# A change to a kernel

A Trainium2 kernel in Tile for eight cores. Each change is traced through the code before it is run; then its result is given, and at the end why.

## The inputs

From the reference program:

~~~python
kernel_name = 'mk_prb_d1_jaxref_r8_0e0523'
~~~

The reference program's inputs, by name, type and shape, before any split over the cores:

~~~text
L0_attn_x: bfloat16 [32, 256, 128]
L0_attn_Wq: bfloat16 [128, 128]
L0_attn_bq: bfloat16 [128]
L0_attn_Wk: bfloat16 [128, 128]
L0_attn_bk: bfloat16 [128]
L0_attn_Wv: bfloat16 [128, 128]
L0_attn_bv: bfloat16 [128]
L0_attn_Wl: bfloat16 [128, 128]
L0_attn_bl: bfloat16 [128]
L0_attn_Wo: bfloat16 [128, 128]
L0_attn_bo: bfloat16 [128]
L0_ffn_gate_w: bfloat16 [128, 8]
L0_ffn_gate_b: bfloat16 [8]
L0_ffn_w1: bfloat16 [8, 128, 512]
L0_ffn_b1: bfloat16 [8, 512]
L0_ffn_w2: bfloat16 [8, 512, 128]
L0_ffn_b2: bfloat16 [8, 128]
L0_ffn_ln_g: bfloat16 [128]
L0_ffn_ln_b: bfloat16 [128]
~~~

## The kernel

This version passes the check below. Lines that stand in the diff are not repeated here, as marked.

~~~python
import numpy as np
import concourse.bass as bass
from concourse import mybir
from concourse.libnrt import PhysicalAddress, get_dma_mask_from_physical, logical_to_physical_core_id
dt = mybir.dt
AF = mybir.ActivationFunctionType
ALU = mybir.AluOpType
AX = mybir.AxisListType
BF, F32, I32 = dt.bfloat16, dt.float32, dt.int32
SHARD = ("core_a", "core_b", "hbm")
NT = 8
NB = 4
NS = 23
CSH = 40.0
def input_shard_spec():
    return {"L0_attn_x": (SHARD, None, None)}
def bc(ap, axis, shape):
    return ap.unsqueeze(axis).to_broadcast(shape)
def kernel(tc, ins, outs):
    nc = tc.nc
    out = outs[0][:, :, :]
    g = {k.replace("L0_attn_", "").replace("L0_ffn_", ""): v[tuple(slice(None) for _ in v.shape)] for k, v in ins.items()}
    from contextlib import ExitStack
    with ExitStack() as es:
        sp = es.enter_context(tc.sbuf_pool(name="sb", bufs=1))
        rot = es.enter_context(tc.sbuf_pool(name="rot", bufs=3))
        ps_s = es.enter_context(tc.psum_pool(name="ps_s", bufs=2))
        ps_al = es.enter_context(tc.psum_pool(name="ps_al", bufs=1))
        ps_g = es.enter_context(tc.psum_pool(name="ps_g", bufs=1))
        ps_y = es.enter_context(tc.psum_pool(name="ps_y", bufs=1))
        dp = es.enter_context(tc.tile_pool(name="dp", bufs=1, space=bass.MemoryType.DRAM))
        def T(shape, dtype=F32, name=None):
            return sp.tile(shape, dtype, name=name)
        nc.scalar.preload_act_table_set("natural_log_exp_and_others")
        x_sb = T([128, NT, 128], BF, "x_sb")
        xv = g["x"].rearrange("b (p h) d -> p b h d", h=2)
        x4 = x_sb[:].rearrange("p (b h) d -> p b h d", h=2)
        wk = T([128, 128], BF, "wk"); wl = T([128, 128], BF, "wl"); wq = T([128, 128], BF, "wq")
        wv = T([128, 128], BF, "wv"); wo = T([128, 128], BF, "wo"); gw = T([128, 8], BF, "gw")
        bcol = T([128, 3], BF, "bcol")
        nc.sync.dma_start(out=x4[:, 0:1], in_=xv[:, 0:1])
        nc.sync.dma_start(out=wk[:], in_=g["Wk"])
        nc.sync.dma_start(out=wl[:], in_=g["Wl"])
        nc.sync.dma_start(out=wq[:], in_=g["Wq"])
        nc.sync.dma_start(out=bcol[:, 0:1], in_=g["bq"].unsqueeze(1))
        nc.sync.dma_start(out=wv[:], in_=g["Wv"])
        nc.sync.dma_start(out=x4[:, 1:4], in_=xv[:, 1:4])
        nc.sync.dma_start(out=gw[:], in_=g["gate_w"])
        gbb = T([128, 8], BF, "gbb")
        nc.sync.dma_start(out=gbb[:], in_=g["gate_b"].partition_broadcast(128))
        w1 = T([128, 8, 512], BF, "w1"); w1r = T([128, 8, 512], BF, "w1r"); w2 = T([128, 8, 4, 128], BF, "w2")
        nc.sync.dma_start(out=w1[:], in_=g["w1"].rearrange("e d f -> d e f"))
        nc.sync.dma_start(out=w1r[:], in_=g["w1"][:, 127, :].partition_broadcast(128))
        nc.sync.dma_start(out=bcol[:, 1:2], in_=g["bv"].unsqueeze(1))
        nc.sync.dma_start(out=bcol[:, 2:3], in_=g["bl"].unsqueeze(1))
        nc.sync.dma_start(out=wo[:], in_=g["Wo"])
        crow = T([1, 3, 128], BF, "crow")
# ... lines 58 to 63 stand in the diff
        nc.gpsimd.iota(iop[:], [[1, 128]], base=0, channel_multiplier=-1, allow_small_or_imprecise_dtypes=True)
        nc.vector.tensor_scalar(ident[:], iop[:], 0.0, None, op0=ALU.is_equal)
        utri = T([128, 128], BF, "utri")
        nc.vector.tensor_scalar(utri[:], iop[:], 0.0, None, op0=ALU.is_gt)
        ones = T([128, 128], BF, "ones")
        nc.vector.memset(ones[:], 1.0)
        iota8 = T([128, 8], F32, "iota8")
        nc.gpsimd.iota(iota8[:], [[1, 8]], base=0, channel_multiplier=0, allow_small_or_imprecise_dtypes=True)
        pcol = T([128, 1], I32, "pcol")
        nc.gpsimd.iota(pcol[:], [[0, 1]], base=0, channel_multiplier=1)
        pc2 = T([128, 1], I32, "pc2")
        nc.vector.tensor_scalar(pc2[:], pcol[:], 3, 3, op0=ALU.logical_shift_right, op1=ALU.bitwise_and)
        pc2f = T([128, 1], F32, "pc2f")
        nc.vector.tensor_copy(pc2f[:], pc2[:])
        msk = T([128, 4], F32, "msk"); mskb = T([128, 4], BF, "mskb")
        nc.vector.tensor_scalar(msk[:], iota8[:, 0:4], pc2f[:], None, op0=ALU.is_equal)
# ... lines 80 to 86 stand in the diff
        nc.vector.memset(epsc[:], 1e-5)
# ... lines 88 to 102 stand in the diff
            nc.vector.tensor_copy(xnT[:, t0 * 128:t1 * 128], p[:].rearrange("p a b -> p (a b)"))
        wT = T([128, 2, 128], BF, "wT")
        wkl = T([128, 2, 128], BF, "wkl")
        bqc = T([128, 1], F32, "bqc")
        bvb = T([128, 128], BF, "bvb")
# ... lines 108 to 154 stand in the diff
                    j = 2 * jp + jj
                    nc.tensor.matmul(s_ps[:, jj, kb * 256:kb * 256 + 256],
                                     lhsT=kz[32 * j:32 * j + 32, i, b * 256 + kb * 128:b * 256 + kb * 128 + 128],
                                     rhs=qT[32 * j:32 * j + 32, b * 256:b * 256 + 256], start=True, stop=True)
            P = rot.tile([128, 2, 512], BF, name="P", tag="P")
# ... lines 160 to 193 stand in the diff
        nc.vector.tensor_tensor(L8[:], bc(iota8[:], 2, [128, 8, 8]), bc(iota8[:], 1, [128, 8, 8]), op=ALU.is_ge)
        iot23 = T([1, NS], F32, "iot23")
        nc.gpsimd.iota(iot23[:], [[1, NS]], base=0, channel_multiplier=0, allow_small_or_imprecise_dtypes=True)
        stok = T([128, NS], F32, "stok"); sprob = T([128, NS], F32, "sprob"); stok_i = T([128, NS], I32, "stok_i")
        xsl = T([128, NS, 128], BF, "xsl")
        iof = T([128, 128], F32, "iof")
        nc.gpsimd.iota(iof[:], [[1, 128]], base=0, channel_multiplier=0, allow_small_or_imprecise_dtypes=True)
        iob = T([128, 128], BF, "iob")
        nc.vector.tensor_copy(iob[:], iof[:])
        t128 = T([128, 16], F32, "t128")
# ... lines 204 to 344 stand in the diff
                v = nc.tensor.value_load(eid_i[0:1, i:i + 1], min_val=0, max_val=7)
                for c in range(4):
                    nc.tensor.matmul(ye_ps[:, i - a, :], lhsT=hT[:, i, c * 128:c * 128 + 128],
                                     rhs=w2f[:, bass.ds(v * 512 + c * 128, 128)], start=(c == 0), stop=False)
                nc.tensor.matmul(ye_ps[:, i - a, :], lhsT=ones[:], rhs=b2f[:, bass.ds(v * 128, 128)], start=False, stop=True)
            nc.vector.tensor_copy(ye[:, a:z, :], ye_ps[:, 0:z - a, :])
        def combine(i, yy):
            cm = rot.tile([128, 1024], BF, name="cm", tag="cm")
            nc.vector.tensor_scalar(cm[:], iot_t[:], stok[:, i:i + 1], sprob[:, i:i + 1], op0=ALU.is_equal, op1=ALU.mult)
            for t in range(NT):
                nc.tensor.matmul(yy[t // 4][:, t % 4, :], lhsT=cm[:, t * 128:t * 128 + 128], rhs=ye[:, i, :],
                                 start=(i == 0 and t % 4 == 0), stop=(i == NS - 1), skip_group_check=True)
        zz = T([128, NT, 128], F32, "zz")
        gB = T([128, 128], F32, "gB"); cB = T([128, 128], F32, "cB")
        xc = T([128, NT, 128], F32, "xc")
        def consts():
            p0 = ps_g.tile([128, 8], F32, name="pbv", tag="g")
            nc.tensor.matmul(p0[:, 0:1], lhsT=wl[:], rhs=bcol[:, 1:2], start=True, stop=True)
            blf = T([128, 1], F32, "blf"); bvlc = T([128, 1], F32, "bvlc")
            nc.vector.tensor_copy(blf[:], bcol[:, 2:3])
            nc.vector.tensor_scalar(bvlc[:], p0[:, 0:1], blf[:], None, op0=ALU.add)
            nc.vector.tensor_scalar(bvb[:], ones[:], bvlc[:], None, op0=ALU.mult)
            p = ps_g.tile([128, 512], F32, name="pc", tag="g")
            nc.tensor.matmul(p[:, 0:128], lhsT=ones[0:1, :], rhs=crow[0:1, 2, :], start=True, stop=True)
            nc.tensor.matmul(p[:, 128:256], lhsT=bvb[:], rhs=wo[:], start=True, stop=False)
            nc.tensor.matmul(p[:, 128:256], lhsT=ones[0:1, :], rhs=crow[0:1, 0, :], start=False, stop=False)
            nc.tensor.matmul(p[:, 128:256], lhsT=ones[0:1, :], rhs=crow[0:1, 1, :], start=False, stop=True)
            nc.vector.tensor_copy(gB[:], p[:, 0:128])
            nc.vector.tensor_copy(cB[:], p[:, 128:256])
            nc.gpsimd.tensor_tensor(xc[:], x_sb[:], bc(cB[:], 1, [128, NT, 128]), op=ALU.add)
        st2 = T([128, NT, 6], F32, "st2"); mv2 = T([128, NT, 2], F32, "mv2")
        lv = T([128, NT], F32, "lv2"); rs = T([128, NT], F32, "rs2")
        zn = T([128, NT, 128], F32, "zn")
        def ffn_ln(yy):
            for t in range(NT):
                nc.vector.bn_stats(st2[:, t, :], yy[t // 4][:, t % 4, :])
                nc.vector.bn_aggr(mv2[:, t, :], st2[:, t, :])
            nc.scalar.activation(lv[:], mv2[:, :, 1], AF.Ln, bias=epsc[:])
            nc.scalar.activation(rs[:], lv[:], AF.Exp, scale=-0.5)
            for t in range(NT):
                nc.vector.tensor_scalar(zn[:, t, :], yy[t // 4][:, t % 4, :], mv2[:, t, 0:1], rs[:, t:t + 1],
                                        op0=ALU.subtract, op1=ALU.mult)
                if t % 2:
                    s2 = slice(t - 1, t + 1)
                    nc.gpsimd.tensor_tensor(zn[:, s2, :], zn[:, s2, :], bc(gB[:], 1, [128, 2, 128]), op=ALU.mult)
                    nc.gpsimd.tensor_tensor(zz[:, s2, :], zn[:, s2, :], xc[:, s2, :], op=ALU.add)
# ... lines 391 to 397 stand in the diff
            for h in range(2):
                nc.tensor.matmul(p[:, h * 128:h * 128 + 128], lhsT=attnT[:, b, h * 128:h * 128 + 128], rhs=wo[:], start=True, stop=True)
            nc.vector.tensor_tensor(mine[b][:], p[:, 0:256], zz[:, 2 * b:2 * b + 2, :].rearrange("p a d -> p (a d)"), op=ALU.add)
            for arm in tc.SwitchCoreId([mybir.EngineType.Pool], n=128):
                lg = arm.logical
                rank = lg % 8
                phys = [logical_to_physical_core_id(lg - rank + r, arm.node_id_4, trn_type="TRN2") for r in range(8)]
                masks = [get_dma_mask_from_physical(phys[r], phys[0]) for r in range(8)]
                if rank == 0:
                    if b == 0:
                        cc.wait_entry_barrier(synchronizes=[e[:] for e in every])
                    cc.wait_inc(cc.sems[b], sum(bin(m).count("1") for m in masks[1:]), acquire=[every[b][:]])
                else:
                    pa = PhysicalAddress.from_phys(phys[0])
                    cc.remote_dma(every[b][:, rank - 1, :], mine[b][:], remote_sem=cc.sems[b], pid=pa.pnc,
# ... lines 413 to 443 stand in the diff
~~~

## The check

Each version is built for the chip and then run in the instruction-level simulator with its race detector on. The run must end, and the outputs must be finite and agree with the reference within bounds. A version can fail by a data race, a semaphore race, a deadlock, NaN or inf, wrong values, a read of memory that it has not written, or a refusal by the build. The simulator fills memory that was never written with NaN and refuses most reads of bytes that still belong to an earlier tile. Tile gives a tile its slot at its first write; tiles of one tag take their slots in the order in which the code first writes them, while other ready work may be reordered; a deadlock over slots is found when the kernel is built.

## Change 1, to the kernel above

~~~diff
--- before.py
+++ after.py
@@ -58,6 +58,11 @@
         for i, n in enumerate(("bo", "ln_b", "ln_g")):
             nc.sync.dma_start(out=crow[:, i, :], in_=g[n].unsqueeze(0))
         b2p = T([128, 8, 128], BF, "b2p")
+        nc.vector.memset(b2p[:], 0.0)
+        nc.sync.dma_start(out=b2p[0:1], in_=g["b2"].unsqueeze(0))
+        xs = dp.tile([NT * 128, 128], BF, name="xs")
+        def load_w2():
+            nc.sync.dma_start(out=w2[:], in_=g["w2"].rearrange("e (c f) d -> f e c d", f=128))
         ident_np = np.eye(128, dtype=np.float32)
         ident = T([128, 128], BF, "ident")
         iop = T([128, 128], F32, "iop")
@@ -80,7 +85,6 @@
         nc.vector.tensor_scalar(mskb[:], iota8[:, 0:4], pc2f[:], None, op0=ALU.is_equal)
         pcolf = T([128, 1], F32, "pcolf")
         nc.vector.tensor_copy(pcolf[:], pcol[:])
-        xs = dp.tile([NT * 128, 128], BF, name="xs")
         st = T([128, NT, 6], F32, "st"); mv = T([128, NT, 2], F32, "mv")
         lnv = T([128, NT], F32, "lnv"); rstd = T([128, NT], F32, "rstd")
         epsc = T([128, 1], F32, "epsc")
@@ -88,15 +92,19 @@
         xn = T([128, NT, 128], BF, "xn")
         xnT = T([128, NT * 128], BF, "xnT")
         xT = T([128, NT * 128], BF, "xT")
-        def ln(t0, t1):
+        def stats(t0, t1):
             for t in range(t0, t1):
                 nc.vector.bn_stats(st[:, t, :], x_sb[:, t, :])
+            for t in range(t0, t1):
                 nc.vector.bn_aggr(mv[:, t, :], st[:, t, :])
+        def ln_rstd(t0, t1):
             nc.scalar.activation(lnv[:, t0:t1], mv[:, t0:t1, 1], AF.Ln, bias=epsc[:])
             nc.scalar.activation(rstd[:, t0:t1], lnv[:, t0:t1], AF.Exp, scale=-0.5)
+        def ln_x(eng, t0, t1):
             for t in range(t0, t1):
-                nc.vector.tensor_scalar(xn[:, t, :], x_sb[:, t, :], mv[:, t, 0:1], rstd[:, t:t + 1],
-                                        op0=ALU.subtract, op1=ALU.mult)
+                eng.tensor_scalar(xn[:, t, :], x_sb[:, t, :], mv[:, t, 0:1], rstd[:, t:t + 1],
+                                  op0=ALU.subtract, op1=ALU.mult)
+        def ln_t(t0, t1):
             p = ps_y.tile([128, t1 - t0, 128], BF, name="ptr", tag="y0")
             for t in range(t0, t1):
                 nc.tensor.transpose(p[:, t - t0, :], xn[:, t, :], ident[:])
@@ -108,47 +116,56 @@
         def wprep():
             p = ps_g.tile([128, 2, 128], BF, name="pw", tag="g")
             nc.tensor.transpose(p[:, 0, :], wk[:], ident[:])
+            nc.scalar.copy(wT[:, 0, :], p[:, 0, :])
+            nc.vector.tensor_copy(bqc[:], bcol[:, 0:1])
+            p2 = ps_al.tile([128, 256], F32, name="pw2", tag="al")
+            nc.tensor.matmul(p2[:, 0:128], lhsT=wT[:, 0, :], rhs=wl[:], start=True, stop=True)
+            nc.scalar.copy(wkl[:, 0, :], p2[:, 0:128])
+        def wprep_v():
+            p = ps_g.tile([128, 2, 128], BF, name="pwv", tag="g")
             nc.tensor.transpose(p[:, 1, :], wv[:], ident[:])
-            nc.scalar.copy(wT[:].rearrange("p a b -> p (a b)"), p[:].rearrange("p a b -> p (a b)"))
-            p2 = ps_g.tile([128, 512], F32, name="pw2", tag="g")
-            nc.tensor.matmul(p2[:, 0:128], lhsT=wT[:, 0, :], rhs=wl[:], start=True, stop=True)
+            nc.scalar.copy(wT[:, 1, :], p[:, 1, :])
+            p2 = ps_al.tile([128, 256], F32, name="pwv2", tag="al")
             nc.tensor.matmul(p2[:, 128:256], lhsT=wT[:, 1, :], rhs=wl[:], start=True, stop=True)
-            nc.scalar.copy(wkl[:].rearrange("p a b -> p (a b)"), p2[:, 0:256])
-            nc.vector.tensor_copy(bqc[:], bcol[:, 0:1])
+            nc.scalar.copy(wkl[:, 1, :], p2[:, 128:256])
         qT = T([128, NT * 128], BF, "qT")
         kT = T([128, NT * 128], BF, "kT")
         kz = T([128, 4, NT * 128], BF, "kz")
         vx = T([128, NT, 16, 9], BF, "vx")
         nc.gpsimd.memset(vx[:, :, :, 8:9], 1.0)
-        def proj(b0, b1):
-            c0, c1 = b0 * 256, b1 * 256
-            for b in range(b0, b1):
-                s, e = b * 256, b * 256 + 256
-                p = ps_y.tile([128, 512], F32, name="pq", tag="y1")
-                nc.tensor.matmul(p[:, 0:256], lhsT=wq[:], rhs=xnT[:, s:e], start=True, stop=True)
-                nc.tensor.matmul(p[:, 256:512], lhsT=wkl[:, 0, :], rhs=xnT[:, s:e], start=True, stop=True)
-                if b == 0:
-                    nc.scalar.copy(kT[:, s:e], p[:, 256:512])
-                    nc.vector.tensor_scalar(qT[:, s:e], p[:, 0:256], bqc[:], None, op0=ALU.add)
-                    for i in range(4):
-                        nc.vector.tensor_scalar(kz[:, i, s:e], kT[:, s:e], msk[:, i:i + 1], None, op0=ALU.mult)
-                else:
-                    nc.vector.tensor_copy(kT[:, s:e], p[:, 256:512])
-                    nc.vector.tensor_scalar(qT[:, s:e], p[:, 0:256], bqc[:], None, op0=ALU.add)
-                    nc.gpsimd.tensor_tensor(kz[:, :, s:e], bc(kT[:, s:e], 1, [128, 4, 256]), bc(mskb[:], 2, [128, 4, 256]),
-                                            op=ALU.mult)
-                pv = ps_y.tile([128, 512], F32, name="pv", tag="y1")
-                for h in range(2):
-                    t = 2 * b + h
-                    nc.tensor.matmul(pv[:, h * 128:h * 128 + 128], lhsT=xnT[:, t * 128:t * 128 + 128],
-                                     rhs=wkl[:, 1, :], start=True, stop=True)
-                nc.vector.tensor_copy(vx[:, 2 * b:2 * b + 2, :, 0:8].rearrange("p t h d -> p (t h) d"),
-                                      pv[:, 0:256].rearrange("p (a d) -> p a d", d=8))
+        def proj_qk(b):
+            s, e = b * 256, b * 256 + 256
+            p = ps_y.tile([128, 512], F32, name="pk", tag="y1")
+            p2 = p
+            if b == 0:
+                p2 = ps_y.tile([128, 512], F32, name="pq", tag="y0")
+            nc.tensor.matmul(p[:, 0:256], lhsT=wkl[:, 0, :], rhs=xnT[:, s:e], start=True, stop=True)
+            nc.tensor.matmul(p2[:, 256:512], lhsT=wq[:], rhs=xnT[:, s:e], start=True, stop=True)
+            if b == 0:
+                nc.scalar.activation(qT[:, s:e], p2[:, 256:512], AF.Identity, bias=bqc[:])
+                nc.vector.tensor_scalar(kz[:, 0, s:e], p[:, 0:256], msk[:, 0:1], None, op0=ALU.mult)
+                nc.scalar.copy(kT[:, s:e], p[:, 0:256])
+                for i in range(1, 4):
+                    nc.vector.tensor_scalar(kz[:, i, s:e], kT[:, s:e], msk[:, i:i + 1], None, op0=ALU.mult)
+            else:
+                nc.vector.tensor_copy(kT[:, s:e], p[:, 0:256])
+                nc.vector.tensor_scalar(qT[:, s:e], p[:, 256:512], bqc[:], None, op0=ALU.add)
+                for i in range(4):
+                    nc.vector.tensor_scalar(kz[:, i, s:e], kT[:, s:e], msk[:, i:i + 1], None, op0=ALU.mult)
+        def proj_v(b):
+            pv = ps_y.tile([128, 512], F32, name="pv", tag="y1")
+            for h in range(2):
+                t = 2 * b + h
+                nc.tensor.matmul(pv[:, h * 128:h * 128 + 128], lhsT=xnT[:, t * 128:t * 128 + 128],
+                                 rhs=wkl[:, 1, :], start=True, stop=True)
+            nc.vector.tensor_copy(vx[:, 2 * b:2 * b + 2, :, 0:8].rearrange("p t h d -> p (t h) d"),
+                                  pv[:, 0:256].rearrange("p (a d) -> p a d", d=8))
         attnT = T([128, NB, 256], BF, "attnT")
         scale = 1.0 / np.sqrt(8.0)
         cshc = T([128, 1], F32, "cshc")
         nc.vector.memset(cshc[:], -CSH)
-        def qk(b, jp, i):
+        def qk(b, u):
+            jp, i = u // 4, u % 4
             s_ps = ps_s.tile([128, 2, 512], F32, name="s_ps", tag="s")
             for kb in range(2):
                 for jj in range(2):
@@ -160,34 +177,38 @@
             nc.scalar.activation(P[:].rearrange("p a b -> p (a b)"), s_ps[:].rearrange("p a b -> p (a b)"),
                                  AF.Exp, scale=scale, bias=cshc[:])
             return P
-        def av(b, jp, i, P, o_ps):
+        def av(b, u, P, o_ps):
+            jp, i = u // 4, u % 4
             for jj in range(2):
                 h = 4 * (2 * jp + jj) + i
                 for qh in range(2):
                     for kb in range(2):
                         nc.tensor.matmul(o_ps[:, qh, h, :], lhsT=P[:, jj, kb * 256 + qh * 128:kb * 256 + qh * 128 + 128],
                                          rhs=vx[:, 2 * b + kb, h, :], start=(kb == 0), stop=(kb == 1))
+        o_sb = T([128, NB, 2, 128], BF, "o_sb")
         def norm(b, o_ps):
             r = rot.tile([128, 2, 16], F32, name="rcp", tag="rcp")
             nc.vector.reciprocal(r[:], o_ps[:, :, :, 8])
-            o = rot.tile([128, 2, 128], BF, name="o_sb", tag="o_sb")
-            nc.vector.tensor_tensor(o[:].rearrange("p t (h d) -> p (t h) d", d=8),
+            nc.vector.tensor_tensor(o_sb[:, b].rearrange("p t (h d) -> p (t h) d", d=8),
                                     o_ps[:, :, :, 0:8].rearrange("p t h d -> p (t h) d"),
                                     bc(r[:].rearrange("p t h -> p (t h)"), 2, [128, 32, 8]), op=ALU.mult)
+        def norm_t(b):
             pt = ps_g.tile([128, 2, 128], BF, name="pot", tag="g")
             for h in range(2):
-                nc.tensor.transpose(pt[:, h, :], o[:, h, :], ident[:])
+                nc.tensor.transpose(pt[:, h, :], o_sb[:, b, h, :], ident[:])
             nc.vector.tensor_copy(attnT[:, b, :], pt[:].rearrange("p a b -> p (a b)"))
-        def attn(b):
-            al = ps_al.tile([128, 2, 16, 9], F32, name="al", tag="al")
-            prev = None
-            for u in range(8):
-                P = qk(b, u // 4, u % 4)
-                if prev is not None:
-                    av(b, prev[0] // 4, prev[0] % 4, prev[1], al)
-                prev = (u, P)
-            av(b, prev[0] // 4, prev[0] % 4, prev[1], al)
-            norm(b, al)
+        class Attn:
+            def __init__(self, b, u):
+                self.b, self.u = b, u
+            def produce(self):
+                self.P = qk(self.b, self.u)
+            def consume(self):
+                if self.u == 0:
+                    als[self.b] = ps_al.tile([128, 2, 16, 9], F32, name="al", tag="al")
+                av(self.b, self.u, self.P, als[self.b])
+                if self.u == 7:
+                    norm(self.b, als[self.b])
+        als = {}
         iotaC = T([128, 8], F32, "iotaC")
         nc.gpsimd.iota(iotaC[:], [[128, 8]], base=0, channel_multiplier=0, allow_small_or_imprecise_dtypes=True)
         L8 = T([128, 8, 8], F32, "L8")
@@ -204,141 +225,130 @@
         nc.gpsimd.iota(t128[:], [[0, 2], [128, NT]], base=0, channel_multiplier=0, allow_small_or_imprecise_dtypes=True)
         eid_i = T([1, NS], I32, "eid_i")
         prob = T([128, 2, NT], F32, "prob")
-        xo = T([128, NT, 128], BF, "xo")
-        def stage_rows():
-            nc.gpsimd.tensor_copy(xo[:, :, 0:127], xn[:, :, 0:127])
-            nc.gpsimd.memset(xo[:, :, 127:128], 1.0)
-            nc.sync.dma_start(out=xs[:].rearrange("(t p) r -> p t r", p=128), in_=xo[:])
-        def route():
+        S3 = [128, NT, 8]
+        S4 = [128, 2, NT, 8]
+        S8 = [128, 8, 8]
+        R = {}
+        def xt_t():
             p = ps_y.tile([128, NT, 128], BF, name="ptr2", tag="y0")
             for t in range(NT):
                 nc.tensor.transpose(p[:, t, :], x_sb[:, t, :], ident[:])
-            nc.scalar.copy(xT[:], p[:].rearrange("p a b -> p (a b)"))
-            pg = ps_y.tile([128, 512], F32, name="pg", tag="y1")
+            nc.vector.tensor_copy(xT[:], p[:].rearrange("p a b -> p (a b)"))
+        def route_gate():
+            pg = R["pg"] = ps_y.tile([128, 512], F32, name="pg", tag="y1")
             for t in range(NT):
                 nc.tensor.matmul(pg[:, t * 8:t * 8 + 8], lhsT=xT[:, t * 128:t * 128 + 128], rhs=gw[:], start=True, stop=True)
             nc.tensor.matmul(pg[:, 64:72], lhsT=ones[:], rhs=gw[:], start=True, stop=True)
-            S3 = [128, NT, 8]
-            cs = T([128, 8], F32, "cs")
+        cs = T([128, 8], F32, "cs"); lg = T(S3, F32, "lg"); lg2 = T(S3, F32, "lg2"); lg3 = T(S3, F32, "lg3"); lg4 = T(S3, F32, "lg4")
+        mx = T(S3, F32, "mx"); mi = T(S3, dt.uint32, "mi"); mif = T([128, 2, NT], F32, "mif")
+        oh = T(S4, F32, "oh"); cum = T(S3, BF, "cum"); dv = T([128, NT], F32, "dv"); ex = T([128, NT], F32, "ex")
+        ex1 = T([128, NT], F32, "ex1")
+        def route_top():
+            pg = R["pg"]
             nc.vector.tensor_copy(cs[:], pg[:, 64:72])
-            lg = T(S3, F32, "lg")
             nc.vector.tensor_tensor(lg[:], bc(mv[:, :, 0], 2, S3), bc(cs[:], 1, S3), op=ALU.mult)
-            lg2 = T(S3, F32, "lg2")
             nc.vector.tensor_tensor(lg2[:], pg[:, 0:64].rearrange("p (t e) -> p t e", e=8), lg[:], op=ALU.subtract)
-            lg3 = T(S3, F32, "lg3")
             nc.vector.tensor_tensor(lg3[:], lg2[:], bc(rstd[:], 2, S3), op=ALU.mult)
-            lg4 = T(S3, F32, "lg4")
             nc.vector.tensor_tensor(lg4[:], lg3[:], bc(gbb[:], 1, S3), op=ALU.add)
-            mx = T(S3, F32, "mx"); mi = T(S3, dt.uint32, "mi")
-            for t in range(NT):
-                nc.vector.max_with_indices(mx[:, t, :], mi[:, t, :], lg4[:, t, :])
-            mif = T([128, 2, NT], F32, "mif")
+            for t in range(NT):
+                nc.vector.max(mx[:, t, :], lg4[:, t, :])
+            for t in range(NT):
+                nc.vector.max_index(mi[:, t, :], mx[:, t, :], lg4[:, t, :])
+            nc.vector.tensor_tensor(dv[:], mx[:, :, 1], mx[:, :, 0], op=ALU.subtract)
             nc.vector.tensor_copy(mif[:], mi[:].rearrange("p t k -> p k t")[:, 0:2, :])
-            S4 = [128, 2, NT, 8]
-            oh = T(S4, F32, "oh")
+            nc.scalar.activation(ex[:], dv[:], AF.Exp, scale=1.0 / 0.9)
             nc.vector.tensor_tensor(oh[:].rearrange("p k t e -> p (k t) e"),
                                     bc(mif[:].rearrange("p k t -> p (k t)"), 2, [128, 16, 8]),
                                     bc(iota8[:], 1, [128, 16, 8]), op=ALU.is_equal)
-            cum = T([128, 4, 16, 8], BF, "cum")
-            nc.vector.memset(cum[:], 0.0)
-            nc.vector.tensor_tensor(cum[:, 0, 8:16, :], oh[:, 0], oh[:, 1], op=ALU.add)
-            for l in range(3):
-                nc.vector.tensor_tensor(cum[:, l + 1, 8:16, :], cum[:, l, 8:16, :], cum[:, l, 8 - 2 ** l:16 - 2 ** l, :], op=ALU.add)
-            pp = ps_y.tile([128, 512], F32, name="pp", tag="y1")
-            nc.tensor.matmul(pp[:, 0:64], lhsT=utri[:], rhs=cum[:, 0, 8:16, :].rearrange("p t e -> p (t e)"), start=True, stop=False)
-            nc.tensor.matmul(pp[:, 0:64], lhsT=ones[:], rhs=cum[:, 3, 7:15, :].rearrange("p t e -> p (t e)"), start=False, stop=True)
-            pn = ps_g.tile([128, 512], F32, name="pn", tag="g")
-            nc.tensor.matmul(pn[:, 0:8], lhsT=ones[:], rhs=cum[:, 3, 15, :], start=True, stop=True)
-            dv = T([128, NT], F32, "dv")
-            nc.vector.tensor_tensor(dv[:], mx[:, :, 1], mx[:, :, 0], op=ALU.subtract)
-            ex = T([128, NT], F32, "ex")
-            nc.scalar.activation(ex[:], dv[:], AF.Exp, scale=1.0 / 0.9)
-            ex1 = T([128, NT], F32, "ex1")
-            nc.vector.tensor_scalar(ex1[:], ex[:], 1.0, None, op0=ALU.add)
-            nc.vector.reciprocal(prob[:, 0, :], ex1[:])
-            nc.vector.tensor_tensor(prob[:, 1, :], prob[:, 0, :], ex[:], op=ALU.mult)
-            nn = T([128, 8], F32, "nn")
+            nc.vector.tensor_tensor(cum[:], oh[:, 0], oh[:, 1], op=ALU.add)
+        def route_count():
+            c2 = cum[:].rearrange("p t e -> p (t e)")
+            pn = R["pn"] = ps_g.tile([128, 512], F32, name="pn", tag="g")
+            for t in range(NT):
+                nc.tensor.matmul(pn[:, 0:8], lhsT=ones[:], rhs=cum[:, t, :], start=(t == 0), stop=(t == NT - 1))
+            pp = R["pp"] = ps_y.tile([128, 512], F32, name="pp", tag="y1")
+            nc.tensor.matmul(pp[:, 0:64], lhsT=utri[:], rhs=c2, start=True, stop=False)
+            for t in range(1, NT):
+                nc.tensor.matmul(pp[:, 8 * t:64], lhsT=ones[:], rhs=c2[:, 0:64 - 8 * t], start=False, stop=(t == NT - 1))
+        nn = T([128, 8], F32, "nn"); ccm = T(S8, F32, "ccm"); ct = T([128, 8], F32, "ct"); cl = T(S8, F32, "cl")
+        en = T([128, 8], F32, "en"); sbt = T([128, 8], F32, "sbt"); pos = T(S3, F32, "pos"); po = T(S4, F32, "po")
+        sl = T([128, 16], F32, "sl"); sl_i = T([128, 16], I32, "sl_i"); lt = T([128, 2, 16], I32, "lt"); ltf = T([128, 2, 16], F32, "ltf")
+        ohl = T([128, 16, 128], BF, "ohl"); oht = T([128, 16, NS], BF, "oht"); rr = T([128, 16, 3, NS], BF, "rr")
+        ee = T([1, NS, 8], F32, "ee"); ef = T([1, NS], F32, "ef")
+        def route_slot():
+            pn, pp = R["pn"], R["pp"]
             nc.vector.tensor_copy(nn[:], pn[:, 0:8])
-            S8 = [128, 8, 8]
-            cc = T([128, 8, 8], F32, "cc")
-            nc.vector.tensor_tensor(cc[:], bc(nn[:], 2, [128, 8, 8]), bc(iotaC[:], 1, [128, 8, 8]), op=ALU.is_gt)
-            ct = T([128, 8], F32, "ct")
-            nc.vector.tensor_reduce(ct[:], cc[:], AX.X, ALU.add)
-            cl = T(S8, F32, "cl")
+            nc.vector.tensor_tensor(ccm[:], bc(nn[:], 2, S8), bc(iotaC[:], 1, S8), op=ALU.is_gt)
+            nc.vector.tensor_reduce(ct[:], ccm[:], AX.X, ALU.add)
             nc.vector.tensor_tensor(cl[:], bc(ct[:], 1, S8), L8[:], op=ALU.mult)
-            en = T([128, 8], F32, "en")
             nc.vector.tensor_reduce(en[:], cl[:], AX.X, ALU.add)
-            sb = T([128, 8], F32, "sbt")
-            nc.vector.tensor_tensor(sb[:], en[:], ct[:], op=ALU.subtract)
-            pos = T(S3, F32, "pos")
-            nc.vector.scalar_tensor_tensor(pos[:], bc(sb[:], 1, S3), 128.0, pp[:, 0:64].rearrange("p (t e) -> p t e", e=8),
+            nc.vector.tensor_tensor(sbt[:], en[:], ct[:], op=ALU.subtract)
+            nc.vector.scalar_tensor_tensor(pos[:], bc(sbt[:], 1, S3), 128.0, pp[:, 0:64].rearrange("p (t e) -> p t e", e=8),
                                            op0=ALU.mult, op1=ALU.add)
-            po = T(S4, F32, "po")
-            for k in range(2):
-                nc.vector.tensor_tensor(po[:, k], oh[:, k], pos[:], op=ALU.mult)
-            sl = T([128, 2, NT], F32, "sl")
-            nc.vector.tensor_reduce(sl[:].rearrange("p k t -> p (k t)"), po[:].rearrange("p k t e -> p (k t) e"), AX.X, ALU.add)
-            sl_i = T([128, 16], I32, "sl_i")
-            nc.vector.tensor_copy(sl_i[:], sl[:].rearrange("p k t -> p (k t)"))
-            lt = T([128, 2, 16], I32, "lt")
+            nc.vector.tensor_tensor(po[:], oh[:], bc(pos[:], 1, S4), op=ALU.mult)
+            nc.vector.tensor_reduce(sl[:], po[:].rearrange("p k t e -> p (k t) e"), AX.X, ALU.add)
+            nc.vector.tensor_copy(sl_i[:], sl[:])
             nc.vector.tensor_scalar(lt[:, 0, :], sl_i[:], 127, None, op0=ALU.bitwise_and)
             nc.vector.tensor_scalar(lt[:, 1, :], sl_i[:], 7, None, op0=ALU.logical_shift_right)
-            ltf = T([128, 2, 16], F32, "ltf")
+            nc.vector.tensor_scalar(ex1[:], ex[:], 1.0, None, op0=ALU.add)
             nc.vector.tensor_copy(ltf[:], lt[:])
-            ohl = T([128, 16, 128], BF, "ohl")
-            for kt in range(16):
-                nc.vector.tensor_scalar(ohl[:, kt, :], iob[:], ltf[:, 0, kt:kt + 1], None, op0=ALU.is_equal)
-            oht = T([128, 16, NS], BF, "oht")
+            nc.vector.reciprocal(prob[:, 0, :], ex1[:])
             nc.vector.tensor_tensor(oht[:], bc(ltf[:, 1, :], 2, [128, 16, NS]), bc(iof[:, 0:NS], 1, [128, 16, NS]), op=ALU.is_equal)
-            rr = T([128, 16, 3, NS], BF, "rr")
+            nc.vector.tensor_tensor(prob[:, 1, :], prob[:, 0, :], ex[:], op=ALU.mult)
             nc.vector.tensor_scalar(rr[:, :, 0, :], oht[:], pcolf[:], None, op0=ALU.mult)
             nc.vector.tensor_tensor(rr[:, :, 1, :], oht[:], bc(t128[:], 2, [128, 16, NS]), op=ALU.mult)
             nc.vector.tensor_tensor(rr[:, :, 2, :], oht[:], bc(prob[:].rearrange("p k t -> p (k t)"), 2, [128, 16, NS]), op=ALU.mult)
-            pz = ps_y.tile([128, 3, NS], F32, name="pz", tag="y0")
+            for kt in range(16):
+                nc.vector.tensor_scalar(ohl[:, kt, :], iob[:], ltf[:, 0, kt:kt + 1], None, op0=ALU.is_equal)
+        tlo = T([128, NS], F32, "tlo")
+        def route_list():
+            pz = R["pz"] = ps_y.tile([128, 3, NS], F32, name="pz", tag="y1")
             for kt in range(16):
                 nc.tensor.matmul(pz[:].rearrange("p a n -> p (a n)"), lhsT=ohl[:, kt, :], rhs=rr[:, kt].rearrange("p a n -> p (a n)"),
                                  start=(kt == 0), stop=(kt == 15))
+            nc.vector.tensor_copy(tlo[:], pz[:, 0, :])
+            nc.vector.tensor_tensor(stok_i[:], tlo[:], pz[:, 1, :], op=ALU.add)
+            for i in range(NS):
+                nc.gpsimd.indirect_dma_start(xsl[:, i, :], None, xs[:], bass.IndirectOffsetOnAxis(stok_i[:, i:i + 1], 0))
+            nc.vector.tensor_copy(stok[:], stok_i[:])
             nc.vector.tensor_copy(sprob[:], pz[:, 2, :])
-            tl = T([128, NS], F32, "tl")
-            nc.vector.tensor_copy(tl[:], pz[:, 0, :])
-            nc.vector.tensor_tensor(stok[:], tl[:], pz[:, 1, :], op=ALU.add)
-            nc.vector.tensor_copy(stok_i[:], stok[:])
-            ee = T([1, NS, 8], F32, "ee")
             nc.vector.tensor_tensor(ee[:], bc(iot23[:], 2, [1, NS, 8]), bc(en[0:1, :], 1, [1, NS, 8]), op=ALU.is_ge)
-            ef = T([1, NS], F32, "ef")
             nc.vector.tensor_reduce(ef[:], ee[:], AX.X, ALU.add)
             nc.vector.tensor_scalar(eid_i[:], ef[:], 7.0, None, op0=ALU.min)
-            for i in range(NS):
-                nc.gpsimd.indirect_dma_start(xsl[:, i, :], None, xs[:], bass.IndirectOffsetOnAxis(stok_i[:, i:i + 1], 0))
         w1f = T([128, 8, 512], BF, "w1f")
         w1v = w1f[:].rearrange("p e f -> p (e f)")
         w2f = w2[:].rearrange("p e c d -> p (e c d)")
         b2f = b2p[:].rearrange("p e d -> p (e d)")
         xgT = T([128, NS, 128], BF, "xgT")
+        nc.gpsimd.memset(xgT[96:128], 1.0)
         hT = T([128, NS, 512], BF, "hT")
         ye = T([128, NS, 128], BF, "ye")
         iot_t = T([128, 1024], dt.float16, "iot_t")
         nc.gpsimd.iota(iot_t[:], [[1, 1024]], base=0, channel_multiplier=0, allow_small_or_imprecise_dtypes=True)
-        def w1prep():
-            for a in range(0, 8, 2):
-                nc.gpsimd.tensor_tensor(w1f[:, a:a + 2, :], w1[:, a:a + 2, :], w1r[:, a:a + 2, :], op=ALU.subtract)
+        def w1prep(a, z):
+            for e in range(a, z):
+                nc.vector.tensor_tensor(w1f[:, e, :], w1[:, e, :], w1r[:, e, :], op=ALU.subtract)
+        def w1bias():
             nc.sync.dma_start(out=w1f[127:128, :, :], in_=g["b1"].unsqueeze(0))
-            nc.sync.dma_start(out=w2[:], in_=g["w2"].rearrange("e (c f) d -> f e c d", f=128))
-            nc.gpsimd.memset(b2p[:], 0.0)
-            nc.sync.dma_start(out=b2p[0:1], in_=g["b2"].unsqueeze(0))
         def gather(a, z):
             p = ps_g.tile([128, 4, 128], BF, name="pxg", tag="g")
             for i in range(a, z):
                 nc.tensor.transpose(p[:, i - a, :], xsl[:, i, :], ident[:])
-            nc.vector.tensor_copy(xgT[:, a:z, :], p[:, 0:z - a, :])
-        def up(a, z):
-            h_ps = ps_s.tile([128, 2, 512], F32, name="h_ps", tag="s")
-            for i in range(a, z):
-                v = nc.tensor.value_load(eid_i[0:1, i:i + 1], min_val=0, max_val=7)
-                for c in range(4):
-                    nc.tensor.matmul(h_ps[:, i - a, c * 128:c * 128 + 128], lhsT=w1v[:, bass.ds(v * 512 + c * 128, 128)],
-                                     rhs=xgT[:, i, :], start=True, stop=True)
-            nc.scalar.activation(hT[:, a:z, :].rearrange("p a b -> p (a b)"), h_ps[:, 0:z - a].rearrange("p a b -> p (a b)"), AF.Gelu)
+            nc.vector.tensor_copy(xgT[0:127, a:z, :], p[0:127, 0:z - a, :])
+        class Ffn:
+            def __init__(self, a, z):
+                self.a, self.z = a, z
+            def produce(self):
+                a, z = self.a, self.z
+                h_ps = ps_s.tile([128, 2, 512], F32, name="h_ps", tag="s")
+                for i in range(a, z):
+                    v = nc.tensor.value_load(eid_i[0:1, i:i + 1], min_val=0, max_val=7)
+                    for c in range(4):
+                        nc.tensor.matmul(h_ps[:, i - a, c * 128:c * 128 + 128], lhsT=w1v[:, bass.ds(v * 512 + c * 128, 128)],
+                                         rhs=xgT[:, i, :], start=True, stop=True)
+                nc.scalar.activation(hT[:, a:z, :].rearrange("p a b -> p (a b)"), h_ps[:, 0:z - a].rearrange("p a b -> p (a b)"), AF.Gelu)
+            def consume(self):
+                down(self.a, self.z)
         def down(a, z):
             ye_ps = ps_g.tile([128, 4, 128], F32, name="ye_ps", tag="g")
             for i in range(a, z):
@@ -391,7 +401,7 @@
         mine = [T([128, 256], BF, f"mine{b}") for b in range(NB)]
         every = [T([128, 7, 256], BF, f"every{b}") for b in range(NB)]
         for b in range(NB):
-            nc.any.memset(every[b][:], 0.0)
+            nc.vector.memset(every[b][:], 0.0)
         ov = out.rearrange("(r b) (p h) d -> b p r (h d)", b=NB, h=2)
         def final(b, cc):
             p = ps_g.tile([128, 512], F32, name="po", tag="g")
@@ -413,31 +423,98 @@
                                   routing_id=pa.rid, dma_engine_mask=masks[rank])
             nc.sync.dma_start(out=ov[b][:, 0, :], in_=mine[b][:])
             nc.sync.dma_start(out=ov[b][:, 1:8, :], in_=every[b][:])
-        ln(0, 2)
+        def store_xs():
+            nc.sync.dma_start(out=xs[:].rearrange("(t p) r -> p t r", p=128), in_=xn[:])
+        yy = []
+        def open_y():
+            yy.append(ps_y.tile([128, 4, 128], F32, name="y0", tag="y0"))
+            yy.append(ps_y.tile([128, 4, 128], F32, name="y1", tag="y1"))
+        def comb(i):
+            if not yy:
+                open_y()
+            combine(i, yy)
+        EXPSET = "natural_log_exp_and_others"
+        ffn_at = list(range(0, NS, 2))
+        NA = 4
+        jobs = [Attn(b, u) for b in range(2) for u in range(8)]
+        jobs += [Ffn(a, min(a + 2, NS)) for a in ffn_at[:NA]]
+        jobs += [Attn(2, u) for u in range(8)]
+        jobs += [Ffn(a, min(a + 2, NS)) for a in ffn_at[NA:]]
+        jobs += [Attn(3, u) for u in range(8)]
+        nj = len(jobs)
+        nA, n2, nB, n3 = 16, 16 + NA, 24 + NA, 24 + len(ffn_at)
+        fill = {n: [] for n in range(nj)}
+        def at(n, f, *a):
+            fill[n].append((f, a))
+        at(0, stats, 2, 8)
+        at(0, xt_t)
+        at(0, ln_rstd, 2, 8)
+        at(0, route_gate)
+        at(0, ln_x, nc.gpsimd, 4, 8)
+        at(1, route_top)
+        at(1, ln_x, nc.vector, 2, 4)
+        at(1, store_xs)
+        at(2, route_count)
+        at(2, ln_t, 2, 4)
+        at(3, proj_qk, 1)
+        at(3, route_slot)
+        at(4, proj_v, 1)
+        at(5, load_w2)
+        at(6, route_list)
+        at(8, norm_t, 0)
+        for q in range(4):
+            at(8 + q, w1prep, 2 * q, 2 * q + 2)
+        at(11, w1bias)
+        at(11, ln_t, 4, 8)
+        at(12, proj_qk, 2)
+        at(12, proj_v, 2)
+        at(13, proj_qk, 3)
+        at(13, proj_v, 3)
+        at(13, gather, 0, 4)
+        at(15, consts)
+        at(15, gather, 4, 8)
+        at(17, norm_t, 1)
+        at(n2, gather, 8, 12)
+        at(n2 + 3, gather, 12, 16)
+        at(n2 + 6, gather, 16, 20)
+        at(nB, gather, 20, 23)
+        for k in range(2 * NA):
+            at(n2 + k, comb, k)
+        at(nB + 1, norm_t, 2)
+        at(nB, comb, 8) if False else None
+        k = 2 * NA
+        for n in range(n3, nj):
+            for _ in range(2):
+                if k < NS:
+                    at(n, comb, k)
+                    k += 1
+        stats(0, 2)
+        ln_rstd(0, 2)
         wprep()
-        proj(0, 1)
-        ln(2, 8)
-        stage_rows()
-        route()
-        attn(0)
-        proj(1, 2)
-        w1prep()
-        consts()
-        attn(1)
-        for a in range(0, NS, 4):
-            gather(a, min(a + 4, NS))
-        for a in range(0, NS, 2):
-            up(a, min(a + 2, NS))
-            down(a, min(a + 2, NS))
-        nc.scalar.preload_act_table_set("natural_log_exp_and_others")
-        proj(2, 4)
-        attn(2)
-        yy = (ps_y.tile([128, 4, 128], F32, name="y0", tag="y0"), ps_y.tile([128, 4, 128], F32, name="y1", tag="y1"))
-        for i in range(NS):
-            combine(i, yy)
-        ffn_ln(yy)
+        ln_x(nc.vector, 0, 2)
+        ln_t(0, 2)
+        proj_qk(0)
+        def prod(n):
+            if n in (nA, nB):
+                nc.scalar.preload_act_table_set("gelu_and_others")
+            if n in (n2, n3):
+                nc.scalar.preload_act_table_set(EXPSET)
+            jobs[n].produce()
+        prod(0)
+        wprep_v()
+        prod(1)
+        proj_v(0)
         with tc.collective(replica_groups=[list(range(8))], shared_outs=[e[:] for e in every], sems=NB) as cc:
-            for b in range(3):
+            for n in range(nj):
+                if n + 2 < nj:
+                    prod(n + 2)
+                jobs[n].consume()
+                for f, a in fill[n]:
+                    f(*a)
+            while k < NS:
+                comb(k)
+                k += 1
+            ffn_ln(yy)
+            norm_t(3)
+            for b in range(4):
                 final(b, cc)
-            attn(3)
-            final(3, cc)
~~~

### Trace

1. Hunks in the diff's order.
   - Hunk 1: `b2p` is memset on VectorE and row 0 loaded early. `xs` is declared earlier, and `load_w2` holds the `w2` DMA.
   - Hunk 2: the old `xs` line goes.
   - Hunk 3: `ln` is split into `stats`, `ln_rstd`, `ln_x(eng, ...)` and `ln_t` (tag y0).
   - Hunk 4: `wprep` is split, with `pw2`/`pwv2` now in tag `al`. `proj` becomes `proj_qk` (y1, plus y0 for b=0) and `proj_v` (y1). `qk` takes `u`.
   - Hunk 5: `o_sb` becomes one SBUF tile [128,4,2,128]. `norm_t` (tag g) is split off and class `Attn` added.
   - Hunk 6: `route` is split into six parts. `xo` goes. `cum` shrinks to [128,8,8], and `pp`/`pn` are computed differently. `xgT[96:128]` is memset, `w1prep` moves to VectorE, and class `Ffn` is added.
   - Hunk 7: the `every` memsets move to VectorE.
   - Hunk 8: a job list of 44 entries with a fill table replaces the serial order, all inside the collective.

2. Space. PSUM: `s` is [128,2,512] F32, 2 banks × 2 bufs = 4; `al` 1; `g` 1; y0 and y1 2; total 8 banks. The new `pw2` [128,256] F32 is 1 KiB in `al`, so no tag grows past a bank. SBUF: `xo` (2048 B) and three rotating `o_sb` of 512 B leave, `o_sb` of 2048 B enters, and `cum` falls from 1024 to 128 B. The total shrinks.

3. `b2p`: is anything but row 0 read unwritten? `down` reads all 128 rows through `lhsT=ones[:]`. `nc.vector.memset(b2p[:], 0.0)` precedes the DMA into `b2p[0:1]`, and Tile orders the overlap. Closed.

4. The LN constant row. Formerly `xo` carried a 1.0 in column 127. Now `xs` holds plain `xn`, and `xgT` gets 1.0 in partitions 96..127 from `nc.gpsimd.memset(xgT[96:128], 1.0)`. `gather` writes `xgT[0:127, a:z, :]`, which overwrites 96..126 and leaves 127 at 1.0. `w1f` is `w1 - w1r`, with row 127 replaced by `b1`. Since `xn` sums to zero over features, x127·w127 is folded into the others. The values match the old scheme.

5. `w1f`: `w1prep` runs at fills 8..11, two experts each, and covers 0..7. `at(11, w1bias)` is registered after the last `w1prep`, so `b1` lands last. The first reader is `prod(16)`, called at n=14. Closed.

6. Job indices. Jobs 0..15 are Attn 0 and 1; 16..19 Ffn a=0..6; 20..27 Attn 2; 28..35 Ffn a=8..22; 36..43 Attn 3. Then nA=16, n2=20, nB=28, n3=36, nj=44, which agrees with the constants.

7. Are produced data ahead of reads? `prod(n+2)` runs before `fill[n]`.
   - Attn(1,0), job 8, is produced at n=6; `proj_qk(1)` is at 3 and `ln_t(2,4)` at 2.
   - Attn(2,0), job 20, is produced at 18; `proj_qk(2)` is at 12 after `ln_t(4,8)` at 11. `proj_qk(3)` is at 13, job 36 produced at 34.
   - Ffn: job 16 (slots 0,1) is produced at 14 after `gather(0,4)` at 13. Job 18 (4,5) is produced at 16 after `gather(4,8)` at 15. Job 28 (8,9) is produced at 26 after the gather at 20. Job 32 (16,17) is produced at 30 after 26. Job 34 (20,21) is produced at 32 after 28.
   - `load_w2` at 5 precedes `down` at 16.
   - `norm_t(0)` at 8 follows consume(7); `norm_t(1)` at 17 follows 15; `norm_t(2)` at 29 follows 27; `norm_t(3)` is after the loop.
   All in order.

8. Combine: `comb(0..7)` runs at fills 20..27, with `ye` 0..7 written by consume 16..19. From n=36, two per job give 8..22, whose `ye` were written by consume 28..35. Slot 0 comes first, so `start=(i == 0 and t % 4 == 0)` clears each bank once. `stop` comes at 22. The line with `if False` does nothing.

9. Tag order y0/y1: can slots deadlock? `pp` (y1) is written at fill 2. Fill 3 runs `proj_qk(1)`, which takes y1, before `route_slot`, which reads `pp`. Does `route_slot` need anything of `proj_qk(1)`? It reads `pn`, `pp`, `oh`, `L8`, `iotaC`, `ex` and constants, none written there. The matmul into `pk` waits for its slot while the route instructions are ready and may go ahead. They release `pp`, and no cycle forms. `pz` comes after `pv` of b=1 at n=4, and `route_slot` does not read it. `yy` takes y0 and y1 at n=20; the last earlier users are `ln_t(4,8)` (11) and `proj_v(3)` (13), and none follows.

10. Tags g, al, s, P. `pn` (g) at 2 is read in `route_slot`, with no g tile first written between. `consts` opens `pbv`, then `pc`, each read before the next. `al` goes `pw2`, `pwv2`, then al(0), al(1) and so on, each closed by `norm` at u=7 before the next u=0. `P` has 3 slots: at n, the tiles n, n+1, n+2 are live. `s` has 2: `prod(n+2)` waits only for the exp or Gelu of n. Closed.

11. `pp` arithmetic. `utri` writes columns 0:64, then for t=1..7 `ones` adds `c2[:, 0:64-8t]` into `pp[:, 8t:64]`. Block s receives blocks s−1 down to 0: s=1 gets block 0, s=7 gets 0..6. That equals the old exclusive prefix. `pn` sums eight blocks. Counts are exact in fp32, and `cum` entries in BF are 0 or 1.
    Only columns 56:64 carry `stop=True`. The Trainium skill's PSUM page says `last_mm` has no effect on the hardware, so the data are right. Whether the builder's group check, skipped only in `combine`, objects to a stop on a sub-range is not shown. This remains a risk.

12. Other routing operands. `po` uses `bc(pos[:], 1, S4)`: three free dims at most, one a broadcast. `max` and `max_index` replace the fused call over 8 values. `stok_i = tlo + pz[:,1,:]` takes one PSUM input and writes exact integers to I32. `pos` has one PSUM input. `pg`, `pp`, `pz` are read only by VectorE. `mv` and `rstd` are complete before `route_top` at 1, since `stats(2,8)` and `ln_rstd(2,8)` are at 0.

13. GpSimd `ln_x(4,8)` reads `x_sb`, `mv`, `rstd` and writes `xn`, all SBUF, so the no-PSUM rule is kept. `store_xs` at 1 comes after all three `ln_x` calls, and the indirect loads from `xs` follow at 6 as tracked accesses. Old `kz` on GpSimd becomes VectorE `tensor_scalar` with `msk`, giving the same values. For b=0, `qT` uses Identity with `bias=bqc`; `bqc` is written in `wprep`, before `proj_qk(0)`.

14. Half tiles: `pw[:,0]`, `pwv[:,1]`, `pwv2[:,128:256]`, `pk[:,0:256]` and `pq[:,256:512]` are each written and read on the same half. For Ffn a=22, z=23, only half 0 of `h_ps` is written and read.

15. Tables: Gelu ran before without a named preload, so loads are placed as needed; the ScalarE page of the Trainium skill says a back-end pass puts a load before every activation that needs one. A moved preload costs time only.

16. Collective: entry now precedes most work, but the `every` memsets precede it in code and `shared_outs` names those tiles. `cc.wait_inc(... acquire=...)` still guards each `every[b]` with its own semaphore. The rest of the remote call is left out and unchanged.

17. Forecast: no fault was found. The riskiest new access is `pp` held in y1 across `proj_qk(1)`; it is closed by `route_slot` reading nothing that `proj_qk(1)` writes. The remaining doubt is the partial `stop` in `route_count`. A pass is expected.

Verdict before the run: it passes the check (chance of passing: 77 in 100).

### Result

The version passed the check.

## Why change 1 passed

A near version read memory that it had not written, or went out of bounds:

~~~text
concourse.bass_interp.WorkerFailure: Worker process crashed during simulation: 1 (exit code 1), 2 (exit code 1), 3 (exit code 1), 4 (exit code 1), 5 (exit code 1), 6 (exit code 1), 7 (exit code 1), 8 (exit code 1)
Worker 1 raised RuntimeError: Attempt to read data for sbuf tensor xgT_243 (id: 94) accessed memory that's partially uninitialized
(The other workers' errors are in this exception's `raised`, and on stderr.)
~~~

From that version to this one:

~~~diff
--- before.py
+++ after.py
@@ -473,5 +473,5 @@
         at(13, gather, 0, 4)
         at(15, consts)
-        at(16, gather, 4, 8)
+        at(15, gather, 4, 8)
         at(17, norm_t, 1)
         at(n2, gather, 8, 12)
~~~

The tightest place is the lead of two jobs in the new loop: `prod(n + 2)` runs before `fill[n]`, so the operands of a job's produce must come from a fill at least three earlier than the job, or from the start-up code.

Job 18 is `Ffn(4, 6)`, produced at n=16. Its matmuls read `rhs=xgT[:, i, :]`, all 128 partitions, for slots 4 and 5. Only `gather` writes partitions 0 to 95 of those slots; `nc.gpsimd.memset(xgT[96:128], 1.0)` covers the rest. With `at(15, gather, 4, 8)` the gather is traced one trip before the produce, so Tile sees a write followed by a read and orders them.

The near version has `at(16, gather, 4, 8)`. At n=16 the produce is traced first and the gather after it. Slots 4 and 5 then hold only the memset rows, which matches "sbuf tensor xgT_243 ... partially uninitialized"; the message names the tensor, and the slots follow from the single differing line.

The deciding rule comes from the code and the check: Tile takes dependencies in the order the accesses are written, and the simulator refuses most reads of unwritten bytes, this matmul's `rhs` among them. The other gathers keep the lead: 13 before 14, n2=20 before 26, 23 before 28, 26 before 30, 28 before 32.

On a chip. No chip run of this version is shown, and a pass in the simulator leaves that open.

The trace in hindsight. Step 7 decided it: it places job 18 (slots 4,5) at 16 "after `gather(4,8)` at 15", exactly the line the near version moves.

Step 17 names `pp` in y1 as the riskiest access; the near run points to the gather lead instead.

Step 11 is right that in `pp` only columns 56:64 carry `stop=True`: only the last matmul, at t=7, has it. Its doubt about a partial stop is settled: the version passed the check.

Step 16 is false in "left out": the rest of the remote call, `routing_id=pa.rid, dma_engine_mask=masks[rank])`, is printed as the first context line of the diff's last hunk, and it is unchanged.

Step 1 is false in "all inside the collective": the start-up calls from `stats(0, 2)` to `proj_v(0)`, with `prod(0)` and `prod(1)` among them, stand before `with tc.collective`.

To carry over. When a serial kernel is turned into a job list whose produce runs two jobs ahead of its fills, check for every job that each buffer its produce reads but does not itself write is written by a fill at least three trips before the job's consume or by the start-up code.
